# Local-attention layers: the per-layer weight loads on the sync queue and the GpSimd waits in the projection step, with the first trip treated apart

A Trainium2 kernel in raw Bass, reviewed for correctness before it was run.

## The reference

~~~python
import numpy as np
import jax
import jax.numpy as jnp
def _softmax(x, axis=-1):
    return jax.nn.softmax(x, axis=axis)
def _gelu(x):
    return jax.nn.gelu(x, approximate=True)
def _silu(x):
    return jax.nn.silu(x)
def _sigmoid(x):
    return jax.nn.sigmoid(x)
def _layernorm(x, axis=-1, eps=1e-05):
    m = jnp.mean(x, axis=axis, keepdims=True)
    v = jnp.var(x, axis=axis, keepdims=True)
    return (x - m) / jnp.sqrt(v + eps)
def _scatter_add(tgt, idx, src, axis=0):
    return tgt.at[idx].add(src)
def _segment_sum(src, seg, n):
    return jax.ops.segment_sum(src, seg, n)
kernel_name = 'mk_sandwich_d1_jaxref_r8_a1d1c3'
def setup_inputs(seed: int=0):
    np.random.seed(seed)
    _w = jnp.asarray
    def _L0_attn_setup():
        import jax, jax.numpy as jnp
        import numpy as np
        D_MODEL = 128
        N_HEADS = 16
        N_GROUPS = 4
        D_HEAD = D_MODEL // N_HEADS
        HPG = N_HEADS // N_GROUPS
        B, T = (2, 256)
        def _rope(x):
            t, d = (x.shape[2], x.shape[3])
            pos = jnp.arange(t, dtype=jnp.float32)[:, None]
            freq = jnp.exp(-(jnp.arange(0, d, 2, dtype=jnp.float32) / d) * jnp.log(jnp.float32(10000.0)))
            angle = pos * freq
            cos, sin = (jnp.cos(angle), jnp.sin(angle))
            xe, xo = (x[..., ::2], x[..., 1::2])
            re = xe * cos - xo * sin
            ro = xe * sin + xo * cos
            return jnp.stack([re, ro], axis=-1).reshape(x.shape)
        key = jax.random.key(seed)
        ks = jax.random.split(key, 10)
        s = 0.02
        return {'x': jax.random.normal(ks[0], (B, T, D_MODEL), dtype=jnp.float32), 'Wq': jax.random.normal(ks[1], (D_MODEL, D_MODEL), dtype=jnp.float32) * s, 'bq': jax.random.normal(ks[2], (D_MODEL,), dtype=jnp.float32) * s, 'Wk': jax.random.normal(ks[3], (D_MODEL, N_GROUPS * D_HEAD), dtype=jnp.float32) * s, 'bk': jax.random.normal(ks[4], (N_GROUPS * D_HEAD,), dtype=jnp.float32) * s, 'Wv': jax.random.normal(ks[5], (D_MODEL, N_GROUPS * D_HEAD), dtype=jnp.float32) * s, 'bv': jax.random.normal(ks[6], (N_GROUPS * D_HEAD,), dtype=jnp.float32) * s, 'Wo': jax.random.normal(ks[7], (D_MODEL, D_MODEL), dtype=jnp.float32) * s, 'bo': jax.random.normal(ks[8], (D_MODEL,), dtype=jnp.float32) * s}
    _L0_attn_in = _L0_attn_setup()
    def _L0_ffn_setup():
        import jax, jax.numpy as jnp
        import numpy as np
        DIM = 128
        DEPTH = 2
        HEADS = 8
        DIM_HEAD = 64
        WINDOW = 64
        INNER = HEADS * DIM_HEAD
        HID = int(DIM * 4 * 2 / 3)
        B, N = (2, 1024)
        QK_SCALE = 8.0
        def shift_token(t):
            t1, t2 = jnp.split(t, 2, axis=-1)
            t2 = jnp.pad(t2, ((0, 0), (1, 0), (0, 0)))[:, :-1]
            return jnp.concatenate([t1, t2], axis=-1)
        def l2norm(t):
            return t / jnp.clip(jnp.linalg.norm(t, axis=-1, keepdims=True), 1e-12)
        def rotate_half(x):
            x1, x2 = jnp.split(x, 2, axis=-1)
            return jnp.concatenate([-x2, x1], axis=-1)
        def rotary_xpos(q, k):
            n = q.shape[-2]
            half_idx = jnp.arange(0, DIM_HEAD, 2, dtype=jnp.float32)
            inv_freq = 1.0 / 10000.0 ** (half_idx / DIM_HEAD)
            t = jnp.arange(n, dtype=jnp.float32)
            freqs = t[:, None] * inv_freq[None, :]
            freqs = jnp.concatenate([freqs, freqs], axis=-1)
            base = (half_idx + 0.4 * DIM_HEAD) / (1.4 * DIM_HEAD)
            power = (t - n // 2) / float(WINDOW // 2)
            scale = base[None, :] ** power[:, None]
            scale = jnp.concatenate([scale, scale], axis=-1)
            cos, sin = (jnp.cos(freqs), jnp.sin(freqs))
            q = q * cos * scale + rotate_half(q) * sin * scale
            k = k * cos / scale + rotate_half(k) * sin / scale
            return (q, k)
        def local_attention(q, k, v):
            b, h, n, d = q.shape
            w = n // WINDOW
            bq = q.reshape(b, h, w, WINDOW, d) * QK_SCALE
            bk = k.reshape(b, h, w, WINDOW, d)
            bv = v.reshape(b, h, w, WINDOW, d)
            def look_around(t):
                p = jnp.pad(t, ((0, 0), (0, 0), (1, 0), (0, 0), (0, 0)))
                return jnp.concatenate([p[:, :, :w], p[:, :, 1:]], axis=3)
            bk, bv = (look_around(bk), look_around(bv))
            bt = jnp.arange(n).reshape(w, WINDOW)
            btp = jnp.pad(bt, ((1, 0), (0, 0)), constant_values=-1)
            btk = jnp.concatenate([btp[:w], btp[1:]], axis=1)
            sim = jnp.einsum('bhwid,bhwjd->bhwij', bq, bk)
            i = bt[:, :, None]
            j = btk[:, None, :]
            mask = (i < j) | (i > j + WINDOW) | (j == -1)
            sim = jnp.where(mask, -jnp.finfo(sim.dtype).max, sim)
            attn = jax.nn.softmax(sim, axis=-1)
            out = jnp.einsum('bhwij,bhwjd->bhwid', attn, bv)
            return out.reshape(b, h, n, d)
        def _layer(x, wqkv, qs, ksc, wo, lg, lb, w1, b1, w2, b2):
            b, n, _ = x.shape
            h = shift_token(x)
            qkv = h @ wqkv
            q, k, v = jnp.split(qkv, 3, axis=-1)
            to_heads = lambda t: t.reshape(b, n, HEADS, DIM_HEAD).transpose(0, 2, 1, 3)
            q, k, v = (to_heads(q), to_heads(k), to_heads(v))
            q = l2norm(q) * qs
            k = l2norm(k) * ksc
            q, k = rotary_xpos(q, k)
            o = local_attention(q, k, v)
            o = o.transpose(0, 2, 1, 3).reshape(b, n, INNER)
            x = x + o @ wo
            h = shift_token(x)
            mu = h.mean(-1, keepdims=True)
            var = h.var(-1, keepdims=True)
            h = (h - mu) / jnp.sqrt(var + 1e-05) * lg + lb
            h = h @ w1 + b1
            a, g = jnp.split(h, 2, axis=-1)
            h = a * jax.nn.gelu(g, approximate=False)
            x = x + h @ w2 + b2
            return x
        key = jax.random.key(seed)
        ks = jax.random.split(key, 6)
        return {'x': jax.random.normal(ks[0], (B, N, DIM), jnp.float32), 'wqkv': jax.random.normal(ks[1], (DEPTH, DIM, 3 * INNER), jnp.float32) * 0.02, 'q_scale': jnp.ones((DEPTH, DIM_HEAD), jnp.float32), 'k_scale': jnp.ones((DEPTH, DIM_HEAD), jnp.float32), 'wo': jax.random.normal(ks[2], (DEPTH, INNER, DIM), jnp.float32) * 0.02, 'ln_g': jnp.ones((DEPTH, DIM), jnp.float32), 'ln_b': jnp.zeros((DEPTH, DIM), jnp.float32), 'w1': jax.random.normal(ks[3], (DEPTH, DIM, 2 * HID), jnp.float32) * 0.02, 'b1': jnp.zeros((DEPTH, 2 * HID), jnp.float32), 'w2': jax.random.normal(ks[4], (DEPTH, HID, DIM), jnp.float32) * 0.02, 'b2': jnp.zeros((DEPTH, DIM), jnp.float32)}
    _L0_ffn_in = _L0_ffn_setup()
    _d = {'L0_attn_x': _L0_attn_in['x'], 'L0_attn_Wq': _L0_attn_in['Wq'], 'L0_attn_bq': _L0_attn_in['bq'], 'L0_attn_Wk': _L0_attn_in['Wk'], 'L0_attn_bk': _L0_attn_in['bk'], 'L0_attn_Wv': _L0_attn_in['Wv'], 'L0_attn_bv': _L0_attn_in['bv'], 'L0_attn_Wo': _L0_attn_in['Wo'], 'L0_attn_bo': _L0_attn_in['bo'], 'L0_ffn_wqkv': _L0_ffn_in['wqkv'], 'L0_ffn_q_scale': _L0_ffn_in['q_scale'], 'L0_ffn_k_scale': _L0_ffn_in['k_scale'], 'L0_ffn_wo': _L0_ffn_in['wo'], 'L0_ffn_ln_g': _L0_ffn_in['ln_g'], 'L0_ffn_ln_b': _L0_ffn_in['ln_b'], 'L0_ffn_w1': _L0_ffn_in['w1'], 'L0_ffn_b1': _L0_ffn_in['b1'], 'L0_ffn_w2': _L0_ffn_in['w2'], 'L0_ffn_b2': _L0_ffn_in['b2']}
    _x0 = _d['L0_attn_x']
    _d['L0_attn_x'] = jax.random.normal(jax.random.fold_in(jax.random.key(seed), 1), (16, 512, 128), dtype=_x0.dtype)
    del _x0
    return _d
def reference(L0_attn_x, L0_attn_Wq, L0_attn_bq, L0_attn_Wk, L0_attn_bk, L0_attn_Wv, L0_attn_bv, L0_attn_Wo, L0_attn_bo, L0_ffn_wqkv, L0_ffn_q_scale, L0_ffn_k_scale, L0_ffn_wo, L0_ffn_ln_g, L0_ffn_ln_b, L0_ffn_w1, L0_ffn_b1, L0_ffn_w2, L0_ffn_b2):
    def _L0_attn_ref(x, Wq, bq, Wk, bk, Wv, bv, Wo, bo):
        import jax, jax.numpy as jnp
        import numpy as np
        D_MODEL = 128
        N_HEADS = 16
        N_GROUPS = 4
        D_HEAD = D_MODEL // N_HEADS
        HPG = N_HEADS // N_GROUPS
        B, T = (2, 256)
        def _rope(x):
            t, d = (x.shape[2], x.shape[3])
            pos = jnp.arange(t, dtype=jnp.float32)[:, None]
            freq = jnp.exp(-(jnp.arange(0, d, 2, dtype=jnp.float32) / d) * jnp.log(jnp.float32(10000.0)))
            angle = pos * freq
            cos, sin = (jnp.cos(angle), jnp.sin(angle))
            xe, xo = (x[..., ::2], x[..., 1::2])
            re = xe * cos - xo * sin
            ro = xe * sin + xo * cos
            return jnp.stack([re, ro], axis=-1).reshape(x.shape)
        b, t, _ = x.shape
        q = (x @ Wq + bq).reshape(b, t, N_HEADS, D_HEAD).transpose(0, 2, 1, 3)
        k = (x @ Wk + bk).reshape(b, t, N_GROUPS, D_HEAD).transpose(0, 2, 1, 3)
        v = (x @ Wv + bv).reshape(b, t, N_GROUPS, D_HEAD).transpose(0, 2, 1, 3)
        k = jnp.repeat(k, HPG, axis=1)
        v = jnp.repeat(v, HPG, axis=1)
        q = _rope(q)
        k = _rope(k)
        scale = jnp.float32(np.sqrt(D_HEAD))
        scores = jnp.einsum('bhtd,bhsd->bhts', q, k) / scale
        causal = jnp.tril(jnp.ones((t, t), dtype=bool))
        scores = jnp.where(causal, scores, -jnp.inf)
        probs = jax.nn.softmax(scores, axis=-1)
        attn = jnp.einsum('bhts,bhsd->bhtd', probs, v)
        out = attn.transpose(0, 2, 1, 3).reshape(b, t, N_HEADS * D_HEAD)
        return out @ Wo + bo
    def _L0_ffn_ref(x, wqkv, q_scale, k_scale, wo, ln_g, ln_b, w1, b1, w2, b2):
        import jax, jax.numpy as jnp
        import numpy as np
        DIM = 128
        DEPTH = 2
        HEADS = 8
        DIM_HEAD = 64
        WINDOW = 64
        INNER = HEADS * DIM_HEAD
        HID = int(DIM * 4 * 2 / 3)
        B, N = (2, 1024)
        QK_SCALE = 8.0
        def shift_token(t):
            t1, t2 = jnp.split(t, 2, axis=-1)
            t2 = jnp.pad(t2, ((0, 0), (1, 0), (0, 0)))[:, :-1]
            return jnp.concatenate([t1, t2], axis=-1)
        def l2norm(t):
            return t / jnp.clip(jnp.linalg.norm(t, axis=-1, keepdims=True), 1e-12)
        def rotate_half(x):
            x1, x2 = jnp.split(x, 2, axis=-1)
            return jnp.concatenate([-x2, x1], axis=-1)
        def rotary_xpos(q, k):
            n = q.shape[-2]
            half_idx = jnp.arange(0, DIM_HEAD, 2, dtype=jnp.float32)
            inv_freq = 1.0 / 10000.0 ** (half_idx / DIM_HEAD)
            t = jnp.arange(n, dtype=jnp.float32)
            freqs = t[:, None] * inv_freq[None, :]
            freqs = jnp.concatenate([freqs, freqs], axis=-1)
            base = (half_idx + 0.4 * DIM_HEAD) / (1.4 * DIM_HEAD)
            power = (t - n // 2) / float(WINDOW // 2)
            scale = base[None, :] ** power[:, None]
            scale = jnp.concatenate([scale, scale], axis=-1)
            cos, sin = (jnp.cos(freqs), jnp.sin(freqs))
            q = q * cos * scale + rotate_half(q) * sin * scale
            k = k * cos / scale + rotate_half(k) * sin / scale
            return (q, k)
        def local_attention(q, k, v):
            b, h, n, d = q.shape
            w = n // WINDOW
            bq = q.reshape(b, h, w, WINDOW, d) * QK_SCALE
            bk = k.reshape(b, h, w, WINDOW, d)
            bv = v.reshape(b, h, w, WINDOW, d)
            def look_around(t):
                p = jnp.pad(t, ((0, 0), (0, 0), (1, 0), (0, 0), (0, 0)))
                return jnp.concatenate([p[:, :, :w], p[:, :, 1:]], axis=3)
            bk, bv = (look_around(bk), look_around(bv))
            bt = jnp.arange(n).reshape(w, WINDOW)
            btp = jnp.pad(bt, ((1, 0), (0, 0)), constant_values=-1)
            btk = jnp.concatenate([btp[:w], btp[1:]], axis=1)
            sim = jnp.einsum('bhwid,bhwjd->bhwij', bq, bk)
            i = bt[:, :, None]
            j = btk[:, None, :]
            mask = (i < j) | (i > j + WINDOW) | (j == -1)
            sim = jnp.where(mask, -jnp.finfo(sim.dtype).max, sim)
            attn = jax.nn.softmax(sim, axis=-1)
            out = jnp.einsum('bhwij,bhwjd->bhwid', attn, bv)
            return out.reshape(b, h, n, d)
        def _layer(x, wqkv, qs, ksc, wo, lg, lb, w1, b1, w2, b2):
            b, n, _ = x.shape
            h = shift_token(x)
            qkv = h @ wqkv
            q, k, v = jnp.split(qkv, 3, axis=-1)
            to_heads = lambda t: t.reshape(b, n, HEADS, DIM_HEAD).transpose(0, 2, 1, 3)
            q, k, v = (to_heads(q), to_heads(k), to_heads(v))
            q = l2norm(q) * qs
            k = l2norm(k) * ksc
            q, k = rotary_xpos(q, k)
            o = local_attention(q, k, v)
            o = o.transpose(0, 2, 1, 3).reshape(b, n, INNER)
            x = x + o @ wo
            h = shift_token(x)
            mu = h.mean(-1, keepdims=True)
            var = h.var(-1, keepdims=True)
            h = (h - mu) / jnp.sqrt(var + 1e-05) * lg + lb
            h = h @ w1 + b1
            a, g = jnp.split(h, 2, axis=-1)
            h = a * jax.nn.gelu(g, approximate=False)
            x = x + h @ w2 + b2
            return x
        for l in range(DEPTH):
            x = _layer(x, wqkv[l], q_scale[l], k_scale[l], wo[l], ln_g[l], ln_b[l], w1[l], b1[l], w2[l], b2[l])
        return x
    x = L0_attn_x
    x = x + _layernorm(_L0_attn_ref(_layernorm(x, axis=-1), L0_attn_Wq, L0_attn_bq, L0_attn_Wk, L0_attn_bk, L0_attn_Wv, L0_attn_bv, L0_attn_Wo, L0_attn_bo), axis=-1)
    x = x + _layernorm(_L0_ffn_ref(_layernorm(x, axis=-1), L0_ffn_wqkv, L0_ffn_q_scale, L0_ffn_k_scale, L0_ffn_wo, L0_ffn_ln_g, L0_ffn_ln_b, L0_ffn_w1, L0_ffn_b1, L0_ffn_w2, L0_ffn_b2), axis=-1)
    return x
_drawn_inputs = setup_inputs
def setup_inputs(seed=0):
    import zlib
    import numpy as np
    out = dict(_drawn_inputs(seed))
    spreads = {'L0_ffn_q_scale': (1.0, 0.6),
     'L0_ffn_k_scale': (1.0, 0.6),
     'L0_ffn_ln_g': (1.0, 0.6),
     'L0_ffn_ln_b': (0.0, 0.8),
     'L0_ffn_b1': (0.0, 0.8),
     'L0_ffn_b2': (0.0, 0.8)}
    factors = {'L0_attn_Wq': 6.059,
     'L0_attn_bq': 8.0,
     'L0_attn_Wk': 5.969,
     'L0_attn_bk': 8.0,
     'L0_ffn_w1': 7.44,
     'L0_ffn_w2': 7.247}
    for name, (base, spread) in spreads.items():
        noise = np.random.default_rng([zlib.crc32(name.encode()), seed]).standard_normal(out[name].shape)
        drawn = base * np.exp(spread * noise) if base else spread * noise
        out[name] = jnp.asarray(drawn.astype(out[name].dtype))
    for name, factor in factors.items():
        out[name] = (out[name] * factor).astype(out[name].dtype)
    return out
~~~

## The kernel before

This version passed the check below.

Parts that the change does not touch are left out, as marked.

~~~python
from contextlib import ExitStack
import numpy as np
import concourse.bass as bass
from concourse import mybir
F32 = mybir.dt.float32
F32R = mybir.dt.float32r
BF16 = mybir.dt.bfloat16
I32 = mybir.dt.int32
ALU = mybir.AluOpType
ACT = mybir.ActivationFunctionType
AX = mybir.AxisListType.X
P = 128
B, T, D = 16, 512, 128
TT = T // P
EPS = 1e-5
MASKED = -1e30
RSQRT_SEED = 0x5F3759DF
H1, G1, DH1 = 16, 4, 8
J1 = H1 // G1
QK1 = H1 * DH1 + G1 * DH1
QKV1 = QK1 + G1 * DH1
ROWS = P // G1
NEG_MAX = 3 * DH1
SCALE1 = 1.0 / float(np.sqrt(np.float32(DH1)))
CHUNKS = [(3, [g]) for g in range(G1)] + [(2, [g]) for g in range(G1)] + [(1, [0, 1]), (1, [2, 3]), (0, [0, 1, 2, 3])]
NCH = len(CHUNKS)
UNITS = []
# ... lines 28 to 31 left out
NU = len(UNITS)
PLACE = {(g, s): (n, c) for n, un in enumerate(UNITS) for g, s, c in un}
UNIT_BANK = [0, 1, 2, 0, 1, 2, 0, 1, 2, 1]
UNIT_BACK = [next(d for d in range(1, NU + 1) if UNIT_BANK[(n - d) % NU] == UNIT_BANK[n]) for n in range(NU)]
def rope_tables():
# ... lines 37 to 40 left out
    sin = np.repeat(np.sin(angle), 2, axis=1) * np.tile([-1.0, 1.0], DH1 // 2)
    lay = lambda a: np.tile(a, (1, QK1 // DH1)).reshape(TT, P, QK1).transpose(1, 0, 2).astype(np.float32)
    return np.ascontiguousarray(lay(cos)), np.ascontiguousarray(lay(sin))
class Tally:
# ... lines 45 to 47 left out
    def body(self, b):
        p1, p2, p3 = self.parts
        self.base = p1 if isinstance(b, int) and b == 0 else b * (p1 + p2 + p3) + (p1 - p3)
        self.k = 0
    def epilogue(self):
        p1, p2, p3 = self.parts
        self.base, self.k = B * (p1 + p2 + p3) - p3, 0
    def check(self, want):
        assert self.k == want, (self.k, want, self.parts)
# ... lines 57 to 59 left out
def skewed(eng, tallies, prologue, body, epilogue):
# ... lines 61 to 63 left out
    def one(b, slot, first=False, last=False):
# ... lines 65 to 67 left out
        for t in tallies:
            t.check(sum(t.parts) - (t.parts[2] if first else 0) - (t.parts[0] if last else 0))
    one(0, 0, first=True)
    with eng.Fori(1, B - 2, 2) as b:
        one(b, 1)
        one(b + 1, 0)
# ... lines 74 to 77 left out
def sandwich_kernel(nc, x, Wq, bq, Wk, bk, Wv, bv, Wo, bo, wqkv, q_scale, k_scale, wo, ln_g, ln_b, w1, b1, w2, b2,
# ... lines 79 to 81 left out
    with ExitStack() as whole:
        def sem(name):
            return whole.enter_context(nc.semaphore(name))
        def resident(name, shape, dt=F32):
            return whole.enter_context(nc.sbuf_tensor(name, shape, dt))
# ... lines 87 to 89 left out
        x1_dram = nc.dram_tensor("x1_scratch", (B, T, D), F32, kind="Internal").ap()
# ... lines 91 to 101 left out
def causal_attention(nc, sem, ident, ident_bf, x1_v, u, x_v, Wq, bq, Wk, bk, Wv, bv, Wo, bo, cos1, sin1):
    with ExitStack() as ctx:
        def sb(name, shape, dt=F32):
            return ctx.enter_context(nc.sbuf_tensor("a_" + name, shape, dt))
        def banks(name, n):
            return ctx.enter_context(nc.psum_tensor("a_" + name, [P, n, 512], F32))
# ... lines 108 to 148 left out
        LOADS, CONSTS_MADE = 10, 13
# ... lines 150 to 153 left out
        def quads(b, slot, first, last, scores, units, tasks):
# ... lines 155 to 157 left out
            for j in range(J1):
# ... lines 159 to 161 left out
                for k in range(NCH):
                    if j < J1 - 1 or not last:
                        scores(*after, k)
                    if k < NU:
                        units(b, slot, j, k)
                    if (j or not first) and 1 <= k <= TT:
                        task("pv", *before, k - 1)
                    if (j or not first) and k == 6:
                        task("o_turn", *before)
                    if not last:
                        for at, name, *args in PART1:
                            if at == (j, k):
                                task(name, b + 1, 1 - slot, *args)
                    if not first:
                        for at, name, *args in PART3:
                            if at == (j, k):
# ... lines 178 to 202 left out
        @block.sync
        def _(sp):
            row = lambda a: a.rearrange("(a n) -> a n", a=1)
            sp.dma_start(x1[:, 0], x_v[:, 0]).then_inc(first_loaded, 16)
            for dst, src in [
                    (wqkv[:, 0:128], Wq), (wqkv[:, 128:160], Wk), (wqkv[:, 160:192], Wv), (wo[:], Wo),
                    (bqkv[:, 0:128], row(bq).to_broadcast([P, 128])), (bqkv[:, 128:160], row(bk).to_broadcast([P, 32])),
                    (bqkv[:, 160:192], row(bv).to_broadcast([P, 32])), (bo_b[:], row(bo).to_broadcast([P, D])),
                    (cos[:], cos1), (sin[:], sin1)]:
                sp.dma_start(dst, src).then_inc(consts_loaded, 16)
            sp.dma_start(x1[:, 1:B], x_v[:, 1:B]).then_inc(rest_loaded, 16)
            with sp.Fori(0, B) as b:
                sp.wait_ge(x1_made, b + 1)
                sp.dma_start(x1_v[:, bass.ds(b, 1)], x1[:, bass.ds(b, 1)]).then_inc(x1_stored, 16)
            sp.wait_ge(x1_stored, 16 * B)
        @block.gpsimd
        def _(pool):
# ... lines 220 to 259 left out
        def _(act):
# ... lines 261 to 284 left out
            program(act, [uses], nothing, units, dict(
                max_turn=lambda b, slot, j: copy_out(qmT[:, j % 2, :], act_bank),
                x_turn=lambda b, slot: copy_out(xT[:], act_bank), k_turn=k_turn,
                q_turn=lambda b, slot, j: j % 2 or copy_out(qT[:, slot, j, :], act_bank),
                o_turn=o_turn, attn_turn=lambda b, slot: copy_out(aT[:], act_bank), u_turn=u_turn))
        @block.vector
        def _(dve):
# ... lines 292 to 307 left out
            def normed(dst, src, whole=None):
                for t in range(TT):
                    last = dve.tensor_scalar(dst(t), src(t), mv[:, t, 0:1], rstd[:, t:t + 1], ALU.subtract, ALU.mult)
                    if whole and not t:
                        last.then_inc(whole, 1)
                return last
# ... lines 314 to 374 left out
        def _(pe):
# ... lines 376 to 412 left out
            def scores(b, slot, j, c):
# ... lines 414 to 418 left out
                elif j == 0 and c == 0:
                    pe.wait_ge(act_bank_copied, for_act.base + for_act.k)
                    pe.wait_ge(dve_bank_copied, for_dve.base + for_dve.k)
                if not isinstance(n, int) or n >= 2:
                    pe.wait_ge(maxed, n - 1)
                w = (i + 1) * P
# ... lines 425 to 429 left out
            def units(b, slot, j, k):
                n = (b * J1 + j) * NU + k
                if k == 0:
                    pe.wait_ge(act_bank_copied, for_act.base + for_act.k)
                if not isinstance(n, int) or n >= UNIT_BACK[k]:
                    pe.wait_ge(probs_made, n - UNIT_BACK[k] + 1)
                for g, s, col in UNITS[k]:
# ... lines 437 to 440 left out
            def pv(b, slot, j, s):
                n = b * J1 + j
                if s == 0:
                    pe.wait_ge(probs_made, (n + 1) * NU)
                    if not isinstance(n, int) or n >= 1:
                        pe.wait_ge(o_copied, n)
                for g in range(G1):
# ... lines 448 to 482 left out
DEPTH, HEADS, DH, WIN = 2, 8, 64, 64
INNER = HEADS * DH
PAIRS = HEADS // 2
HID = int(D * 4 * 2 / 3)
HC = -(-HID // P)
HREST = HID - (HC - 1) * P
SPAN = P + WIN
QK_SCALE = 8.0
def xpos_tables():
# ... lines 492 to 497 left out
    two = lambda a, sign=1.0: np.concatenate([sign * a, a], axis=1)
    rows = np.stack([np.stack([two(np.cos(angle) * s), two(np.cos(angle) / s)] if not k else
                              [two(np.sin(angle) * s, -1.0), two(np.sin(angle) / s, -1.0)], axis=1)
                     for k, s in ((0, scale), (1, scale))], axis=1)
    return np.ascontiguousarray(rows.reshape(TT, P, 2, 2, DH).transpose(1, 0, 2, 3, 4).astype(np.float32))
NORM2 = 3 + 11
USES = {
    "weights": dict(w0=1, w1=1, x=1, dve=1),
    "project": dict(w0=1, w1=1, x=1), "rs": dict(dve=1 + 11), "turn": dict(w0=1, w1=1),
    "max_turn": dict(x=1), "den_turn": dict(x=1, dve=0), "spread": dict(x=1), "out": dict(x=1),
# ... lines 508 to 516 left out
COUNTED = ("w0", "w1", "x", "dve")
TOTALS = {c: tuple(sum(USES.get(t[1], {}).get(c, 0) for t in part) for part in (PART1B, PART2B, PART3B)) for c in COUNTED}
class Walk:
# ... lines 520 to 526 left out
    def task(self, name, l, b, slot, *args):
        if name in self.tasks:
            self.tasks[name](l, b, slot, *args, at=self.at)
        for c, n in USES.get(name, {}).items():
            self.k[c] += n
    def enter(self, l, b):
        for c, (p1, p2, p3) in TOTALS.items():
            w = USES["weights"].get(c, 0)
            self.base[c] = l * (B * (p1 + p2 + p3) + w)
            if b is None:
                self.k[c] = 0
            elif isinstance(b, int) and b == 0:
                assert self.k[c] == w + p1
            elif isinstance(b, int) and b == B:
                self.k[c] = w + B * (p1 + p2 + p3) - p3
            elif isinstance(b, int):
                self.k[c] = w + b * (p1 + p2 + p3) + p1 - p3
            else:
                self.base[c] = self.base[c] + b * (p1 + p2 + p3)
                self.k[c] = w + p1 - p3
    def body(self, l, b, slot, first=False, last=False):
        self.enter(l, b)
        def between(place):
            for at, name, *args in PART3B:
                if at == place and not first:
                    self.task(name, l, b - 1, 1 - slot, *args)
            for at, name, *args in PART2B:
                if at == place:
                    self.task(name, l, b, slot, *args)
            for at, name, *args in PART1B:
                if at == place and not last:
                    self.task(name, l, b + 1, 1 - slot, *args)
        for h in range(HEADS):
# ... lines 560 to 567 left out
                self.pv(l, b, slot, h - 1, at=self.at)
            between((1, h))
        self.pv(l, b, slot, HEADS - 1, at=self.at)
    def run(self):
        with self.eng.Fori(0, DEPTH) as l:
            self.enter(l, None)
            self.task("weights", l, 0, 0)
            for _, name, *args in PART1B:
                self.task(name, l, 0, 0, *args)
            self.body(l, 0, 0, first=True)
            with self.eng.Fori(1, B - 2, 2) as b:
                self.body(l, b, 1)
                self.body(l, b + 1, 0)
            self.body(l, B - 1, 1, last=True)
            self.enter(l, B)
            for _, name, *args in PART3B:
                self.task(name, l, B - 1, 1, *args)
def local_layers(nc, sem, ident, ident_bf, u, Wqkv, q_scale, k_scale, Wo, ln_g, ln_b, W1, B1, W2, B2, tab2):
    with ExitStack() as ctx:
        def sb(name, shape, dt=F32):
            return ctx.enter_context(nc.sbuf_tensor("b_" + name, shape, dt))
        def banks(name, n):
            return ctx.enter_context(nc.psum_tensor("b_" + name, [P, n, 512], F32))
        w_high = sb("w_high", [D, 3 * INNER], F32R)
        w_low = sb("w_low", [D, 3 * INNER], F32R)
        wo = sb("wo", [P, PAIRS, D])
        w1c = sb("w1c", [D, 2, HC * P])
        w2 = sb("w2", [P, HC, D])
        g_col, b_col = sb("g_col", [D, 1]), sb("b_col", [D, 1])
        bias = sb("bias", [P, 8])
        scales = sb("scales", [P, 2, DH])
        tabs = sb("tabs", [P, TT, 2, 2, DH])
        center = sb("center", [D, D])
        ones = sb("ones", [P, ROWS])
        sel = sb("sel", [P, HEADS], F32R)
        mask_q = sb("mask_q", [P, 2, SPAN], BF16)
        mask_k = sb("mask_k", [P, SPAN], BF16)
        h_high, h_low = sb("h_high", [D, T], F32R), sb("h_low", [D, T], F32R)
        raw = sb("raw", [P, 2, 2, INNER])
        sq = sb("sq", [P, 2, INNER])
        part_b = sb("part_b", [P, 2, INNER])
        qk = sb("qk", [P, TT, 2, INNER])
        ss, rs, tmp = (sb(n, [P, TT * 2 * HEADS]) for n in ("ss", "rs", "tmp"))
        qT = sb("qT", [P, 2, PAIRS, 2, T])
        kT = sb("kT", [P, 2, PAIRS, WIN + T])
        v = sb("v", [P, 2, TT, INNER])
        neg_max = sb("neg_max", [P, TT, P])
        mT = sb("mT", [P, T], F32R)
        probs = sb("probs", [P, 2, 2, 2 * SPAN])
        o_raw = sb("o_raw", [P, PAIRS, T])
        denT = sb("denT", [P, 2, T])
        rden = sb("rden", [P, TT, HEADS])
        oT = sb("oT", [P, PAIRS, T])
        x2 = sb("x2", [D, T])
        h2, sq2 = sb("h2", [D, T]), sb("sq2", [D, T])
        moments = sb("moments", [P, 2 * TT])
        var, rstd, tmp4 = (sb(n, [P, TT]) for n in ("var", "rstd", "tmp4"))
        hid = sb("hid", [P, HC, T])
        w_raw = oT[:].rearrange("p c t -> p (c t)")[:, 0:3 * INNER]
        w1g = o_raw[:, 0:2, 0:HID]
        tab = probs[:].rearrange("p a c k -> p (a c k)")[:, 0:TT * 4 * DH].rearrange("p (i s x d) -> p i s x d", i=TT, s=2, x=2)
        idle = raw[:].rearrange("p a x n -> p (a x n)")
        w1 = idle[:, 0:2 * HC * P].rearrange("p (h n) -> p h n", h=2)
        b1r = idle[0:1, 2 * HC * P:4 * HC * P].rearrange("p (h n) -> p h n", h=2)
        b2r = idle[0:1, 4 * HC * P:4 * HC * P + D]
        w_banks = banks("w", 2)
        x_bank = banks("x", 1)[:, 0]
        s_bank = banks("s", 1)[:, 0]
        st_bank = banks("st", 2)
        o_bank = banks("o", 1)[:, 0]
        den_bank = banks("den", 1)[:, 0]
        w0_bank, w1_bank = w_banks[:, 0], w_banks[:, 1]
        (consts_made, loaded, w0_filled, w0_freed, w1_filled, w1_freed, x_filled, x_freed, dve_step, high_made,
         low_made, split_made, tabs_made, squared, ss_made, a_made, pool_step, c_made, scaled, scores_filled, maxed,
         units_filled, probs_made, pv_done, o_copied, den_done, den_copied, h2_made, gates_made) = (sem("b_" + n) for n in
         """consts_made loaded w0_filled w0_freed w1_filled w1_freed x_filled x_freed dve_step high_made
         low_made split_made tabs_made squared ss_made a_made pool_step c_made scaled scores_filled maxed
         units_filled probs_made pv_done o_copied den_done den_copied h2_made gates_made""".split())
        freed = dict(w0=w0_freed, w1=w1_freed, x=x_freed)
        nothing = lambda *a, **k: None
        seq = lambda l, b: l * B + b
        at_start = lambda b: isinstance(b, int) and b == 0
        LOADS = 14
        block = ctx.enter_context(nc.Block())
        def ds_u(b, rows, cols):
            return u[rows, bass.ds(b, 1), cols].rearrange("p a t -> p (a t)")
        LOW, UP = slice(0, DH), slice(DH, P)
        @block.sync
        def _(sp):
            sp.wait_ge(consts_made, CONSTS_MADE)
            with sp.Fori(0, DEPTH) as l:
                p1, p2, p3 = TOTALS["x"]
                sp.wait_ge(x_freed, l * (B * (p1 + p2 + p3) + 1))
                one = lambda a: a[bass.ds(l, 1)]
                loads = [(tab, tab2), (w_raw, one(Wqkv).rearrange("a p n -> (a p) n")),
                         (wo[:], one(Wo).rearrange("a (c p) n -> p (a c) n", p=P)),
                         (w2[0:HREST, HC - 1, :], one(W2)[:, (HC - 1) * P:HID, :].rearrange("a p n -> (a p) n")),
                         (w2[:, 0:HC - 1, :], one(W2)[:, 0:(HC - 1) * P, :].rearrange("a (c p) n -> p (a c) n", p=P)),
                         (b2r, one(B2)),
                         (g_col[:], one(ln_g).rearrange("a (p n) -> (a p) n", n=1)),
                         (b_col[:], one(ln_b).rearrange("a (p n) -> (a p) n", n=1)),
                         (scales[:, 0, :], one(q_scale).to_broadcast([P, DH])),
                         (scales[:, 1, :], one(k_scale).to_broadcast([P, DH]))]
                for half in range(2):
                    loads += [(w1[:, half, 0:HID], one(W1)[:, :, half * HID:(half + 1) * HID].rearrange("a p n -> (a p) n")),
                              (b1r[:, half, 0:HID], one(B1)[:, half * HID:(half + 1) * HID])]
                for dst, src in loads:
                    sp.dma_start(dst, src).then_inc(loaded, 16)
                assert len(loads) == LOADS
        @block.gpsimd
        def _(pool):
            zero = [center[:], mask_q[:], mask_k[:], qT[:], kT[:, :, :, 0:WIN], neg_max[:], h_high[:].bitcast(F32),
                    h_low[:].bitcast(F32), h2[:], sq2[:], hid[:], w2[:]]
            for a in zero:
                pool.memset(a, 0.0).then_inc(consts_made, 1)
            pool.memset(ones[:], 1.0).then_inc(consts_made, 1)
            n = len(zero) + 1
            pool.wait_ge(consts_made, n)
            select = lambda a, op, fill, base, pattern, mult: pool.affine_select(
                out=a, in_=a, compare_op=op, fill=fill, base=base, pattern=pattern, channel_multiplier=mult).then_inc(consts_made, 1)
            select(center[:], ALU.not_equal, 1.0, 0, [[-1, D]], 1)
            pool.tensor_copy(sel[:], ident[:, 0:HEADS]).then_inc(consts_made, 1)
            select(mask_q[:], ALU.is_ge, MASKED, 0, [[0, 2], [1, SPAN]], -1)
            select(mask_k[:], ALU.is_ge, MASKED, 0, [[1, SPAN]], -1)
            pool.wait_ge(consts_made, n + 4)
            select(mask_q[:], ALU.is_ge, MASKED, WIN, [[0, 2], [-1, SPAN]], 1)
            select(mask_k[:], ALU.is_ge, MASKED, WIN, [[-1, SPAN]], 1)
            pool.tensor_scalar(center[:], center[:], -1.0 / D, None, ALU.add).then_inc(consts_made, 1)
            pool.wait_ge(consts_made, n + 7)
            select(mask_q[:, 1, :], ALU.is_ge, MASKED, -WIN, [[1, SPAN]], 0)
            assert n + 8 == CONSTS_MADE, n + 8
            def project(l, b, slot, i, at):
                n = seq(l, b) * TT + i
                pool.wait_ge(w0_freed, at["w0"] + 1)
                pool.wait_ge(w1_freed, at["w1"] + 1)
                pool.wait_ge(c_made, n)
                if i == 0 and at_start(b):
                    pool.wait_ge(tabs_made, (l + 1) * 3)
                hd = lambda a, lo: a.rearrange("p x (h d) -> p x h d", d=DH)[:, :, :, lo:lo + DH // 2]
                table = lambda x, lo: tabs[:, i, 1, x, lo:lo + DH // 2].rearrange("p (a d) -> p a d", a=1).to_broadcast([P, HEADS, DH // 2])
                for x in range(2):
                    for lo in (0, DH // 2):
                        last = pool.tensor_tensor(part_b[:, x, :].rearrange("p (h d) -> p h d", d=DH)[:, :, lo:lo + DH // 2],
                                                  raw[:, i % 2, x, :].rearrange("p (h d) -> p h d", d=DH)[:, :, DH // 2 - lo:DH - lo],
                                                  table(x, lo), ALU.mult)
                last.then_inc(pool_step, 1)
                pool.wait_ge(pool_step, n + 1)
                pool.wait_ge(a_made, n + 1)
                pool.tensor_tensor(qk[:, i], qk[:, i], part_b[:], ALU.add).then_inc(c_made, 1)
            Walk(pool, nothing, nothing, nothing, dict(project=project)).run()
        @block.scalar
        def _(act):
            act.wait_ge(consts_made, CONSTS_MADE)
            def weights(l, b, slot, at):
                act.wait_ge(loaded, (l + 1) * LOADS * 16)
                act.copy(w_high[:], w_raw).then_inc(split_made, 1)
                act.wait_ge(w0_filled, at["w0"] + 1)
                act.copy(w1c[:, 0, 0:HID], w0_bank[:, 0:HID]).then_inc(w0_freed, 1)
                act.wait_ge(w1_filled, at["w1"] + 1)
                act.copy(w1c[:, 1, 0:HID], w1_bank[:, 0:HID]).then_inc(w1_freed, 1)
            def h(l, b, slot, at):
                act.copy(h_high[LOW, :], ds_u(b, LOW, slice(0, T))).then_inc(high_made, 1)
                act.copy(h_high[UP, 1:T], ds_u(b, UP, slice(0, T - 1))).then_inc(high_made, 1)
            def project(l, b, slot, i, at):
                n = seq(l, b) * TT + i
                act.wait_ge(w0_filled, at["w0"] + 1)
                act.wait_ge(w1_filled, at["w1"] + 1)
                if not at_start(b) or i >= 1:
                    act.wait_ge(ss_made, n)
                if not at_start(b) or i >= 2:
                    act.wait_ge(a_made, n - 1)
                    act.wait_ge(c_made, n - 1)
                act.activation(sq[:], w_banks[:], ACT.Square).then_inc(squared, 1)
                act.copy(raw[:, i % 2, 0, :], w0_bank).then_inc(w0_freed, 1)
                act.copy(raw[:, i % 2, 1, :], w1_bank).then_inc(w1_freed, 1)
                act.wait_ge(x_filled, at["x"] + 1)
                act.copy(v[:, slot, i, :], x_bank).then_inc(x_freed, 1)
            def turn(l, b, slot, i, at):
                act.wait_ge(w1_filled, at["w1"] + 1)
                act.copy(kT[:, slot, :, WIN + i * P:WIN + (i + 1) * P],
                         w1_bank.rearrange("p (c t) -> p c t", c=PAIRS)).then_inc(w1_freed, 1)
            def max_turn(l, b, slot, at):
                act.wait_ge(x_filled, at["x"] + 1)
                act.copy(mT[:], x_bank).then_inc(x_freed, 1)
            def units(l, b, slot, h, c, at):
                n = (seq(l, b) * HEADS + h) * 2 + c
                act.wait_ge(units_filled, n + 1)
                w = 2 * SPAN if c == 0 else SPAN + P
                act.activation(probs[:, h % 2, c, 0:w], st_bank[:, c, 0:w], ACT.Exp, scale=QK_SCALE).then_inc(probs_made, 1)
            def pv(l, b, slot, h, at):
                if h % 2:
                    act.wait_ge(pv_done, seq(l, b) * PAIRS + h // 2 + 1)
                    act.copy(o_raw[:, h // 2, :], o_bank).then_inc(o_copied, 1)
                if h % 4 == 3:
                    act.wait_ge(den_done, seq(l, b) * 2 + h // 4 + 1)
                    act.copy(denT[:, h // 4, :], den_bank).then_inc(den_copied, 1)
            def stat(l, b, slot, at):
                act.wait_ge(x_freed, at["x"])
                act.copy(h2[LOW, :], x2[LOW, :])
                act.copy(h2[UP, 1:T], x2[UP, 0:T - 1])
                act.activation(sq2[LOW, :], x2[LOW, :], ACT.Square)
                act.activation(sq2[UP, 1:T], x2[UP, 0:T - 1], ACT.Square).then_inc(h2_made, 1)
            def up(l, b, slot, c, at):
                act.wait_ge(w0_filled, at["w0"] + 1)
                r = slice(0, P if c < HC - 1 else HREST)
                act.activation(hid[r, c, :], w0_bank[r, :], ACT.Gelu, bias=bias[r, HC + c:HC + c + 1]).then_inc(w0_freed, 1)
            Walk(act, nothing, units, pv, dict(weights=weights, h=h, project=project, turn=turn, max_turn=max_turn,
                                               stat=stat, up=up)).run()
        @block.vector
        def _(dve):
            dve.wait_ge(consts_made, CONSTS_MADE)
            class Steps:
                def __init__(self, at):
                    self.n = at["dve"]
                def __call__(self, instruction):
                    instruction.then_inc(dve_step, 1)
                    self.n = self.n + 1
                    dve.wait_ge(dve_step, self.n)
            def weights(l, b, slot, at):
                step = Steps(at)
                dve.wait_ge(loaded, (l + 1) * LOADS * 16)
                step(dve.tensor_scalar(w1g, w1[:, :, 0:HID], g_col[:], None, ALU.mult))
                dve.wait_ge(split_made, l * 2 + 1)
                dve.tensor_tensor(w_low[:], w_raw, w_high[:].bitcast(F32), ALU.subtract).then_inc(split_made, 1)
                for i in range(TT):
                    last = dve.tensor_tensor(tabs[:, i, 0], tab[:, i, 0], scales[:], ALU.mult)
# ... lines 794 to 801 left out
                for first in (0, HC):
                    dve.tensor_copy(bias[:, first:first + HC - 1], x_bank[:, first:first + HC - 1])
                    dve.tensor_copy(bias[0:HREST, first + HC - 1:first + HC], x_bank[0:HREST, first + HC - 1:first + HC])
                dve.tensor_copy(bias[:, 6:7], x_bank[:, 6:7]).then_inc(x_freed, 1)
            def h(l, b, slot, at):
                dve.wait_ge(high_made, seq(l, b) * 2 + 2)
# ... lines 808 to 827 left out
            def scale(l, b, slot, i, at):
                n = seq(l, b) * TT + i
                dve.wait_ge(c_made, n + 1)
                a = qk[:, i].rearrange("p x (h d) -> p (x h) d", d=DH)
                dve.tensor_tensor(a, a, rs[:, i * 16:(i + 1) * 16].rearrange("p (h a) -> p h a", a=1).to_broadcast([P, 16, DH]),
# ... lines 833 to 843 left out
            def den_turn(l, b, slot, g, at):
                dve.wait_ge(x_filled, at["x"] + 1)
                dve.reciprocal(rden[:, :, 4 * g:4 * g + 4],
                               x_bank.rearrange("p (i h r) -> p i h r", i=TT, h=4)[:, :, :, 0]).then_inc(x_freed, 1)
            def spread(l, b, slot, p, at):
                dve.wait_ge(x_filled, at["x"] + 1)
                dve.tensor_tensor(oT[:, p, :], o_raw[:, p, :], x_bank, ALU.mult).then_inc(x_freed, 1)
            def out(l, b, slot, at):
                dve.wait_ge(x_filled, at["x"] + 1)
                dve.tensor_tensor(x2[:], ds_u(b, slice(0, P), slice(0, T)), x_bank, ALU.add).then_inc(x_freed, 1)
            def stat(l, b, slot, at):
                step = Steps(at)
                dve.wait_ge(x_filled, at["x"] + 1)
                dve.tensor_scalar(moments[:], x_bank[:, 0:2 * TT], 1.0 / D, None, ALU.mult).then_inc(x_freed, 1)
                dve.wait_ge(x_freed, at["x"] + 1)
                step(dve.tensor_tensor(tmp4[:], moments[:, 0:TT], moments[:, 0:TT], ALU.mult))
                step(dve.tensor_tensor(var[:], moments[:, TT:2 * TT], tmp4[:], ALU.subtract))
                step(dve.tensor_scalar(var[:], var[:], 0.0, EPS, ALU.max, ALU.add))
                rsqrt(dve, step, rstd[:], var[:], tmp4[:])
            def rstd_(l, b, slot, at):
                dve.wait_ge(x_filled, at["x"] + 1)
                dve.wait_ge(h2_made, seq(l, b) + 1)
                dve.tensor_tensor(h2[:], h2[:], x_bank, ALU.mult).then_inc(x_freed, 1)
            def up(l, b, slot, c, at):
                dve.wait_ge(w1_filled, at["w1"] + 1)
# ... lines 869 to 872 left out
            def down(l, b, slot, at):
                dve.wait_ge(x_filled, at["x"] + 1)
                dve.scalar_tensor_tensor(ds_u(b, slice(0, P), slice(0, T)), x_bank, bias[:, 6:7], x2[:], ALU.add,
                                         ALU.add).then_inc(x_freed, 1)
            Walk(dve, scores, nothing, nothing, dict(weights=weights, h=h, project=project, rs=rs_, scale=scale, turn=turn,
                 den_turn=den_turn, spread=spread, out=out, stat=stat, rstd=rstd_, up=up, down=down)).run()
        @block.tensor
        def _(pe):
            pe.wait_ge(consts_made, CONSTS_MADE)
            def weights(l, b, slot, at):
                pe.wait_ge(loaded, (l + 1) * LOADS * 16)
                for half in range(2):
# ... lines 885 to 914 left out
            def scores(l, b, slot, h, c, at):
                n = (seq(l, b) * HEADS + h) * 2 + c
                if h == 0 and c == 0:
                    pe.wait_ge(w0_freed, at["w0"])
                    pe.wait_ge(w1_freed, at["w1"])
                    if not at_start(b):
                        pe.wait_ge(maxed, n)
                else:
# ... lines 923 to 930 left out
            def max_turn(l, b, slot, at):
                pe.wait_ge(maxed, (seq(l, b) + 1) * HEADS * 2)
                pe.wait_ge(x_freed, at["x"])
                for i in range(TT):
                    last = pe.transpose(x_bank[:, i * P:(i + 1) * P], neg_max[:, i, :], ident[:])
                last.then_inc(x_filled, 1)
            def units(l, b, slot, h, c, at):
                n = (seq(l, b) * HEADS + h) * 2 + c
                if h == 0:
                    pe.wait_ge(x_freed, at["x"])
                if not at_start(b) or h > 0:
                    pe.wait_ge(probs_made, n - 1)
                for k in range(2):
# ... lines 944 to 952 left out
            def pv(l, b, slot, h, at):
                n = seq(l, b)
                pe.wait_ge(probs_made, (n * HEADS + h + 1) * 2)
                if h % 2 == 0 and not (at_start(b) and h == 0):
                    pe.wait_ge(o_copied, n * PAIRS + h // 2)
                if h % 4 == 0 and not (at_start(b) and h == 0):
                    pe.wait_ge(den_copied, n * 2 + h // 4)
                a = h % 2
# ... lines 961 to 972 left out
            def den_turn(l, b, slot, g, at):
                pe.wait_ge(den_copied, seq(l, b) * 2 + g + 1)
                pe.wait_ge(x_freed, at["x"])
                for i in range(TT):
                    last = pe.transpose(x_bank[:, i * P:(i + 1) * P], denT[:, g, i * P:(i + 1) * P], ident[:])
                last.then_inc(x_filled, 1)
            def spread(l, b, slot, p, at):
                pe.wait_ge(x_freed, at["x"])
                for i in range(TT):
                    for a, r in enumerate((LOW, UP)):
# ... lines 983 to 985 left out
            def out(l, b, slot, at):
                pe.wait_ge(x_freed, at["x"])
                for p in range(PAIRS):
                    last = pe.matmul(x_bank, wo[:, p, :], oT[:, p, :], start=(p == 0), stop=(p == PAIRS - 1))
                last.then_inc(x_filled, 1)
            def stat(l, b, slot, at):
                pe.wait_ge(h2_made, seq(l, b) + 1)
                pe.wait_ge(x_freed, at["x"])
                for k, src in enumerate((h2, sq2)):
                    for i in range(TT):
# ... lines 996 to 1002 left out
            def up(l, b, slot, c, at):
                if c == 0:
                    pe.wait_ge(x_freed, at["x"])
                r = P if c < HC - 1 else HREST
                for half, bank, fr, fl in ((1, w0_bank, "w0", w0_filled), (0, w1_bank, "w1", w1_filled)):
                    pe.wait_ge(freed[fr], at[fr])
                    pe.matmul(bank[0:r, :], w1c[:, half, c * P:c * P + r], h2[:], start=True, stop=True).then_inc(fl, 1)
            def down(l, b, slot, at):
                pe.wait_ge(w1_freed, at["w1"])
                pe.wait_ge(x_freed, at["x"])
                for c in range(HC):
                    last = pe.matmul(x_bank, w2[:, c, :], hid[:, c, :], start=(c == 0), stop=(c == HC - 1))
                last.then_inc(x_filled, 1)
            Walk(pe, scores, units, pv, dict(weights=weights, project=project, turn=turn, max_turn=max_turn, den_turn=den_turn,
                 spread=spread, out=out, stat=stat, rstd=rstd_, up=up, down=down)).run()
CONSTS_MADE = 21
def last_norm(nc, sem, ident, u, x1_v, out_v):
    with ExitStack() as ctx:
        sb = lambda name, shape: ctx.enter_context(nc.sbuf_tensor("c_" + name, shape, F32))
# ... lines 1022 to 1028 left out
        bank = ctx.enter_context(nc.psum_tensor("c_bank", [P, 2, TT, D], F32))
        x1_loaded, copied, turned, dve_step, made = (sem("c_" + n) for n in "x1_loaded copied turned dve_step made".split())
        stored = [sem(f"c_stored_{slot}") for slot in range(2)]
        STEPS = 3 + 11 + 1
        block = ctx.enter_context(nc.Block())
        def twice(eng, one):
            one(0, 0)
            one(1, 1)
            with eng.Fori(2, B - 1, 2) as b:
                one(b, 0)
                one(b + 1, 1)
        @block.sync
        def _(sp):
            sp.dma_start(x1[:], x1_v).then_inc(x1_loaded, 16)
            def one(b, slot):
                sp.wait_ge(made, b + 1)
                sp.dma_start(out_v[:, bass.ds(b, 1)], y[:, slot:slot + 1]).then_inc(stored[slot], 16)
            twice(sp, one)
            for slot in range(2):
                sp.wait_ge(stored[slot], 16 * B // 2)
        @block.scalar
        def _(act):
            def one(b, slot):
                if not isinstance(b, int):
                    act.wait_ge(turned, b - 1)
                act.copy(uf[:, slot, :], u[:, bass.ds(b, 1), :].rearrange("p a t -> p (a t)")).then_inc(copied, 1)
            twice(act, one)
        @block.tensor
        def _(pe):
            def one(b, slot):
                pe.wait_ge(copied, b + 1)
                if not isinstance(b, int):
                    pe.wait_ge(made, b - 1)
                for i in range(TT):
# ... lines 1063 to 1066 left out
        def _(dve):
            dve.wait_ge(x1_loaded, 16)
            def one(b, slot):
# ... lines 1070 to 1085 left out
                rsqrt(dve, step, rstd[:], var[:], tmp[:])
                if not isinstance(b, int):
                    dve.wait_ge(stored[slot], (b - slot) * 8)
                for i in range(TT):
# ... lines 1090 to 1095 left out
NORM = 3 + 11
_INS = ['L0_attn_x', 'L0_attn_Wq', 'L0_attn_bq', 'L0_attn_Wk', 'L0_attn_bk', 'L0_attn_Wv', 'L0_attn_bv', 'L0_attn_Wo', 'L0_attn_bo',
        'L0_ffn_wqkv', 'L0_ffn_q_scale', 'L0_ffn_k_scale', 'L0_ffn_wo', 'L0_ffn_ln_g', 'L0_ffn_ln_b', 'L0_ffn_w1', 'L0_ffn_b1',
        'L0_ffn_w2', 'L0_ffn_b2']
def kernel(**inputs):
    import numpy as _np
    import concourse.bacc as _bacc
    from concourse import mybir as _mybir
    from concourse.bass_utils import run_bass_kernel_spmd as _run
    nc = _bacc.Bacc("TRN2", target_bir_lowering=False, num_devices=1)
    arrays = {f"in_{n}": _np.ascontiguousarray(inputs[n]) for n in _INS}
    arrays["cos1"], arrays["sin1"] = rope_tables()
    arrays["tab2"] = xpos_tables()
    args = [nc.dram_tensor(n, a.shape, _mybir.dt.from_np(a.dtype), kind="ExternalInput").ap() for n, a in arrays.items()]
    args.append(nc.dram_tensor("out_0", (B, T, D), _mybir.dt.float32, kind="ExternalOutput").ap())
# ... lines 1111 to 1114 left out
~~~

## The change

The weight loads of a layer move into a function `load(l)`. The first layer's loads are issued straight away, and the loop covers the later layers, each waiting until the layer before has finished with the x bank. The threshold is written from `TOTALS["x"]` and `USES["weights"]["x"]` instead of unpacked parts and a literal 1. On GpSimd, the first projection tile of a layer no longer waits on `c_made`, since no earlier tile of that layer uses `part_b`.

~~~diff
--- before.py
+++ after.py
@@ -654,11 +654,9 @@
         LOW, UP = slice(0, DH), slice(DH, P)
         @block.sync
         def _(sp):
             sp.wait_ge(consts_made, CONSTS_MADE)
-            with sp.Fori(0, DEPTH) as l:
-                p1, p2, p3 = TOTALS["x"]
-                sp.wait_ge(x_freed, l * (B * (p1 + p2 + p3) + 1))
+            def load(l):
                 one = lambda a: a[bass.ds(l, 1)]
                 loads = [(tab, tab2), (w_raw, one(Wqkv).rearrange("a p n -> (a p) n")),
                          (wo[:], one(Wo).rearrange("a (c p) n -> p (a c) n", p=P)),
                          (w2[0:HREST, HC - 1, :], one(W2)[:, (HC - 1) * P:HID, :].rearrange("a p n -> (a p) n")),
@@ -673,8 +671,12 @@
                               (b1r[:, half, 0:HID], one(B1)[:, half * HID:(half + 1) * HID])]
                 for dst, src in loads:
                     sp.dma_start(dst, src).then_inc(loaded, 16)
                 assert len(loads) == LOADS
+            load(0)
+            with sp.Fori(1, DEPTH) as l:
+                sp.wait_ge(x_freed, l * (B * sum(TOTALS["x"]) + USES["weights"]["x"]))
+                load(l)
         @block.gpsimd
         def _(pool):
             zero = [center[:], mask_q[:], mask_k[:], qT[:], kT[:, :, :, 0:WIN], neg_max[:], h_high[:].bitcast(F32),
                     h_low[:].bitcast(F32), h2[:], sq2[:], hid[:], w2[:]]
@@ -699,9 +701,10 @@
             def project(l, b, slot, i, at):
                 n = seq(l, b) * TT + i
                 pool.wait_ge(w0_freed, at["w0"] + 1)
                 pool.wait_ge(w1_freed, at["w1"] + 1)
-                pool.wait_ge(c_made, n)
+                if not at_start(b) or i > 0:
+                    pool.wait_ge(c_made, n)
                 if i == 0 and at_start(b):
                     pool.wait_ge(tabs_made, (l + 1) * 3)
                 hd = lambda a, lo: a.rearrange("p x (h d) -> p x h d", d=DH)[:, :, :, lo:lo + DH // 2]
                 table = lambda x, lo: tabs[:, i, 1, x, lo:lo + DH // 2].rearrange("p (a d) -> p a d", a=1).to_broadcast([P, HEADS, DH // 2])
~~~

## The check

The check is the build for the chip, then a run in the instruction-level simulator with its race detector on. The run must end, and the outputs must be finite and agree with the reference within bounds. The ways it can end:

A. it passes
B. a data race: two accesses to the same memory (SBUF, PSUM or DRAM) that nothing orders, a PSUM bank conflict among them
C. a semaphore race: a wait that different increments can meet, or an increment or clear that is not ordered with a wait and can change what the wait sees
D. deadlock or hang: instructions wait on each other for ever, whether the build finds the cycle, the simulator stops, or the run times out
E. NaN or inf turns up in an output or on the way
F. wrong values: finite, but they differ from the reference by more than the check allows
G. a read of memory that was never written or still holds another tile's data, or an access out of bounds
H. the build refuses the kernel: no space, an operand or instruction that the hardware rules do not allow, or a check of the builder such as low-precision accumulation
I. the chip stops the program with an error

## The review, before the run

**GpSimd wait that is now conditional (riskiest).** `if not at_start(b) or i > 0` tests `b` and `i` but not `l`. `Walk.run` calls the prologue with the integer `b = 0` in both trips of `Fori(0, DEPTH)`. The wait therefore goes in layer 0, where n = 0 and it was empty. It also goes in layer 1, where n = (1·16+0)·4 = 64 and it was real.

What the wait protected is `part_b`. The last add of layer 0, `pool.tensor_tensor(qk[:, i], qk[:, i], part_b[:], ALU.add).then_inc(c_made, 1)`, brings `c_made` to 64 and reads `part_b`. The first multiplies of layer 1 overwrite it. Program order alone does not suffice: the Trainium skill's GPSIMD Engine Reference says consecutive Pool instructions are no barrier, and that completion gates only what waits on the semaphore. Another path is needed.

That path is `pool.wait_ge(tabs_made, (l + 1) * 3)`, which still stands before the multiplies for `i == 0 and at_start(b)`. In layer 1 it asks for 6, that is, every increment of both layers.
- The tables are written by VectorE in `weights`: `dve.tensor_tensor(tabs[:, i, 0], tab[:, i, 0], scales[:], ALU.mult)`.
- VectorE reaches layer 1's `weights` only after layer 0's `scale` for b = 15, i = 3, which did `dve.wait_ge(c_made, n + 1)` with n + 1 = 64.
- The chain is: last Pool add completes, `c_made` = 64, VectorE, layer 1 tables, `tabs_made` = 6, Pool writes `part_b`.

The lines that increment `tabs_made` are not shown. Since 6 needs all increments, it includes VectorE's for layer 1, whoever else contributes.

**Does the detector accept such a chain?** The earlier version already depends on one. SyncE loads `w1`, which lies in `raw`, over bytes Pool read in layer 0. Its wait is on `x_freed`, and VectorE's waits carry the Pool ordering. ScalarE also skips its `c_made` and `a_made` waits at `at_start(b)`, i = 0, in layer 1. That version passed.

**Other tiles.** Projection with integer b = 0 occurs only in the prologue. Inside `body`, PART1B gets `b + 1`, so the wait stays there. For i = 1 to 3 of the prologue it stays with n = 64·l + i. The inner `pool_step` wait and the `a_made` wait are unchanged, so reading `part_b` and adding into `qk` remain ordered.

**Loads, layer 0.** The removed wait had threshold 0. `sp.wait_ge(consts_made, CONSTS_MADE)` still precedes `load(0)`, so the memset of `w2` is ordered before its load.

**Loads, layer 1.** `Fori(1, DEPTH)` with DEPTH = 2 makes one trip, l = 1; the stop is exclusive, as `Fori(0, B)` with `16 * B` shows. The threshold is 1·(16·(p1+p2+p3) + 1), because `USES["weights"]["x"]` is 1. This is the old number. It covers layer 0's final `down`, so `probs`, `oT`, `o_raw`, `raw` and the weight tiles stay protected as before.

**Semaphore counts.** Each `load` issues 14 DMAs of 16, so `loaded` reaches 224 and then 448, matching `(l + 1) * LOADS * 16`. The second batch starts only after work that waited for 224, so increments cannot mix. `c_made` keeps its producer and count.

**Build.** `a[bass.ds(l, 1)]` now sees the integer 0. Integer `bass.ds` on a DRAM view is already used by `out_v[:, bass.ds(b, 1)]` with b = 0. The leading dimension is still 1, so the rearranges, including `(a c)` for `Wo` and `W2`, give the same shapes. The closure reads only names already defined.

**Deadlock.** One trivial wait and one implied wait disappear, and no wait is added. SyncE's layer 1 wait needs only layer 0's work.

**Values.** Addresses and arithmetic are unchanged, and no new unwritten read appears.

The place that deserves the least trust is the dropped `c_made` wait in layer 1. It is closed only through `tabs_made` and VectorE's `scale` wait.

A 90%, B 5%, C 1%, D 1%, E 0.5%, F 1%, G 0.5%, H 1%, I 0%.

Forecast: A

## The result

The version passed the check.

## Which parts matter

Each of these was run through the same check:

- the change without its part at lines 677 to 677 (from `@block.gpsimd`) of the kernel before: deadlocked ("DeadlockException: Deadlock detected! / simulate(): machine quiescent with 42 timeline(s) still parked — deadlock: /   core 0 I-10451: parked on SemWait { wait: SyncWait { sync_type: semaphore, id: 97, ant_name: Some("barrier_Pool_Activation_PE_DVE_SP_release"), wait_mode: sem_ge_imm, wait_value: Some(1), wait_reg: None }, receive_overhead_ns: 0 }")
- the change without its part at lines 703 to 703 (from `pool.wait_ge(c_made, n)`) of the kernel before: passed the check

## Why

The version passed. Two places carry the risk: the order of the weight loads, and the GpSimd wait that is now conditional.

**Loads.** `load(0)` now stands outside the loop. The wait it loses had the threshold l·(…) with l = 0, so it asked for nothing. `sp.wait_ge(consts_made, CONSTS_MADE)` still comes first, so the load of `w2` follows its memset.

`sp.Fori(1, DEPTH)` with DEPTH = 2 makes one trip, l = 1. Its threshold is 16·sum(TOTALS["x"]) + 1, because `USES` gives `weights` an x of 1. The old literal gave the same number. It counts every x increment of layer 0, VectorE's last `down` included, so layer 1's loads do not overwrite memory that layer 0 still reads. `loaded` reaches 14·16 = 224 and then 448, as `(l + 1) * LOADS * 16` asks.

The run without the part at line 677 shows that the calls are needed.
- In code order, SyncE's body comes first. Without that part it waits for `consts_made`, defines `load` and issues no load.
- Later in the code, `weights` on ScalarE, VectorE and TensorE each wait for `loaded` at 224.
- They wait for increments that no instruction makes. Pool waits in turn on `w0_freed`, which ScalarE frees only after its own `weights` wait.

The message quotes one timeline parked on a barrier release and does not name its engine. That an engine already finished stands there is inferred.

**The wait on `c_made`.** The condition tests `b` and `i`, not `l`. It drops an empty wait in layer 0 (n = 0) and a wait for 64 in layer 1. That wait kept the multiplies into `part_b` behind layer 0's last `pool.tensor_tensor(qk[:, i], qk[:, i], part_b[:], ALU.add)`. Two other paths still order them.

- **Through the tables:** `pool.wait_ge(tabs_made, (l + 1) * 3)` asks for 6 in layer 1. VectorE writes the tables in `weights`, after its layer 0 `scale` waited for `c_made` at 64. The lines that increment `tabs_made` are left out above.
- **Through the banks:** `pool.wait_ge(w0_freed, at["w0"] + 1)` stands just before. In layer 1 the base counts all w0 increments of layer 0, and `weights` adds one, so the wait asks for at least two increments of layer 1. ScalarE's first one follows `act.wait_ge(loaded, (l + 1) * LOADS * 16)` at 448. SyncE issues those loads only after the full `x_freed` count, which includes VectorE's last `down`, which follows VectorE's `scale`.

The run that kept the wait unconditional passed as well, so this part is optional: both forms are ordered.

**Slips, not run.** With `if not at_start(b)` alone, tile i = 1 of the prologue would lose its wait. No line shown then has Pool wait for tile 0's add before it overwrites `part_b`, so the race detector could report it. A threshold with l − 1 would be 0 at l = 1 and release layer 1's loads before layer 0 has finished with `raw`, `oT` and the weights.

**Not settled.** No run removes `tabs_made` or `w0_freed` as well, so the runs do not show that either path alone would do. No run gives a time for either part.

## On a chip

The pass is a simulator result, and nothing shown is a run on a chip. The Trainium skill's GPSIMD Engine Reference says that consecutive Pool instructions are no barrier between its cores; by the code, `part_b` is still ordered across the layers by semaphores. The case that page measured is a read of partitions that a different core wrote, while these elementwise instructions keep each core on its own partitions. Whether issuing the loads this way changes any time on the chip rests on nothing shown.

## The review in hindsight

The forecast was right. The step that decided it was noticing that the new condition ignores `l`, computing n = 64 for layer 1, and then looking for another path to the same `part_b` bytes instead of stopping at the dropped wait. The count of the new `x_freed` threshold against the old literal closed the load side.

One statement is too strong: "It is closed only through `tabs_made` and VectorE's `scale` wait." The wait `pool.wait_ge(w0_freed, at["w0"] + 1)`, two lines above the changed one, gives a second path: through ScalarE's wait for `loaded` at 448, SyncE's `x_freed` wait, and VectorE's program order. The lines that make those waits and increments are printed, while the increments of `tabs_made` are not. Counting that wait for layer 1 would have closed the doubtful place more firmly and left less for the race.

The statement that the dropped wait "was real" in layer 1 is correct as a threshold. The version without it passed, which agrees with the review's view that the wait was implied by others.

## What to carry to other kernels

When a wait becomes conditional on the first trip, list every loop around it and compute its threshold in each: a test on the inner index also drops the wait in later outer trips. Then look for another chain that reaches the same bytes, beginning with the waits that stand beside it, and count each one for the outer trip. When a loop body moves into a function, check that the calls issue each trip exactly once, since in the run without those calls the kernel deadlocked.
